# A change to a kernel

A Trainium2 kernel in raw Bass. Each change is traced through the code before it is run; then its result is given, and at the end why.

## The inputs

From the reference program:

~~~python
kernel_name = 'mk_decoder_preln_d1_seqx_r4_2e1123'
~~~

The reference program's inputs, by name, type and shape:

~~~text
x: float32 [32, 112, 256]
ctx_1024: float32 [32, 375, 256]
mask_BxSxS2_ik1: int32 [32, 112, 375]
L0_attn_norm1_w: float32 [256]
L0_attn_Wq: float32 [256, 256]
L0_attn_Wk: float32 [256, 256]
L0_attn_Wv: float32 [256, 256]
L0_attn_beta_w: float32 [256, 1]
L0_attn_beta_b: float32 [1]
L0_attn_Wo: float32 [256, 256]
L0_attn_alpha_logit: float32 [256]
L0_attn_norm2_w: float32 [256]
L0_attn_w_gate: float32 [256, 512]
L0_attn_w_up: float32 [256, 512]
L0_attn_w_down: float32 [512, 256]
L0_xattn_wq: float32 [256, 256]
L0_xattn_wk: float32 [256, 256]
L0_xattn_wv: float32 [256, 256]
L0_xattn_w_out: float32 [256, 256]
L0_ffn_gate_w: float32 [6, 256]
L0_ffn_gate_b: float32 [6]
L0_ffn_ew1: float32 [6, 256, 256]
L0_ffn_ew2: float32 [6, 256, 256]
L0_ffn_ew3: float32 [6, 256, 256]
L0_ffn_fc1: float32 [256, 256]
L0_ffn_fc2: float32 [256, 256]
L0_ffn_fc3: float32 [256, 256]
~~~

## The kernel

This version passes the check below. Parts that the changes do not touch are left out, as marked.

~~~python
from contextlib import ExitStack
import numpy as np
import concourse.bass as bass
from concourse import mybir
ALU = mybir.AluOpType
ACT = mybir.ActivationFunctionType
F32 = mybir.dt.float32
F32R = mybir.dt.float32r
BF16 = mybir.dt.bfloat16
I32 = mybir.dt.int32
AX = mybir.AxisListType.X
P = 128
B, T, D = 32, 112, 256
S2 = 375
HEADS, HD = 16, 16
FF = 512
NE, EW = 6, 256
GB = 4
G = B // GB
GT = GB * T
DC = D // P
FC = FF // P
KC = 3
KP = S2 // KC
S2E = S2 + 1
HPG = DC * (NE + 1)
# ... lines 27 to 33 stand in the diff
ROWS = 3 * 2 * HD
STAGES = 4
RB = 3
ROUNDS = (B - 3) // RB
DENSE = (3, 7)
HPB = 4
LN_EPS, RMS_EPS = 1e-5, 1e-6
M_SUNEG, M_LE, M_B1, M_BT = 0, 1, 2, 3
N_MASKS = 4 + len(LEVELS)
def shape_constants():
    t = np.arange(T)
    row, col = t[:, None], t[None, :]
    masks = np.zeros((T, N_MASKS, T), np.float32)
    masks[:, M_SUNEG] = np.where(col > row, -1.0, 0.0)
    masks[:, M_LE] = row <= col
    for n, b in enumerate((1,) + LEVELS):
        quarter = (row // (2 * b) == col // (2 * b)) & (row % (2 * b) >= b) & (col % (2 * b) < b)
        if b == 1:
            masks[:, M_B1] = quarter
        masks[:, M_BT + n] = quarter.T
    keep = np.ones((P, GT), np.float32)
    keep[:, ::T] = 0.0
    return {"masks": masks, "ident": np.eye(P, dtype=np.float32), "keep": keep}
def decoder_layer(nc, io, out):
    with ExitStack() as ctx:
        def sb_in(scope):
            return lambda name, shape, dt=F32: scope.enter_context(nc.sbuf_tensor(name, shape, dt))
        def sem(name):
            return ctx.enter_context(nc.semaphore(name))
        sb = sb_in(ctx)
        psum = ctx.enter_context(nc.psum_tensor("psum", [P, 8, 512], F32))
        bank = [psum[:, i, :] for i in range(8)]
        x = sb("x_res", [T, B, D])
        ident = sb("ident_sb", [P, P])
        pcol = sb("pcol", [P, 4, DC])
        alpha = sb("alpha", [P, 2, DC])
        betab = sb("betab", [T, 2])
        gateb = sb("gateb", [T, NE])
        half = sb("neg_half", [T, 2, GB])
        xwq = sb("xwq_sb", [P, DC, D])
        xwo = sb("xwo_sb", [P, DC, D])
        router = sb("router_sb", [P, DC, NE])
        stage = sb("stage", [P, STAGES, DC, EW])
        stats = sb("stats", [T, GB, 6])
        mv = sb("mv", [T, GB, 2])
        rs = sb("rs", [T, 2, GB])
        small = sb("small", [T, 6, GB])
        with ExitStack() as scope:
            w1 = sb_in(scope)
            masks = w1("masks_sb", [T, N_MASKS, T])
            keep = w1("keep_sb", [P, GT])
            decay = w1("decay", [P, DC, GT])
            wparts = {}
            for name, chunks, width in (("q", DC, D), ("k", DC, D), ("v", DC, D), ("o", DC, D)):
                wparts[name] = tuple(w1(f"w{name}_{part}", [P, chunks, width], F32R) for part in ("hi", "lo"))
            wbeta = w1("wbeta", [T, D])
            xn = w1("xn", [T, GB, D])
            h = w1("h", [T, GB, D])
            hThi = w1("hThi", [P, DC, GT], F32R)
            hTlo = w1("hTlo", [P, DC, GT], F32R)
            blogit = w1("blogit", [T, GB])
            bjunk = w1("bjunk", [T, 2, D])
            qT = w1("qT", [P, DC, GT])
            va = w1("va", [P, DC, GT])
            vs = w1("vs", [P, DC, GT])
            kt = w1("kt", [T, GB, D])
            kT = w1("kT", [P, DC, GT])
            vt = w1("vt", [T, GB, D])
            negT = w1("negT", [T, GB, T])
            cT = w1("cT", [T, len(LEVELS), GB, T])
            tri = w1("tri", [T, GB, T])
            triT = w1("triT", [T, GB, T])
            xq = w1("xq", [T, GB, T])
            aT = w1("aT", [T, GB, T])
            y = w1("y", [T, GB, D])
            oThi = w1("oThi", [P, DC, GT], F32R)
            oTlo = w1("oTlo", [P, DC, GT], F32R)
            h2n = w1("h2n", [T, GB, D])
            for name, chunks, width in (("gate", DC, FF), ("up", DC, FF), ("down", FC, D)):
                wparts[name] = tuple(w1(f"w{name}_{part}", [P, chunks, width], F32R) for part in ("hi", "lo"))
            h2Thi = w1("h2Thi", [P, DC, GT], F32R)
            h2Tlo = w1("h2Tlo", [P, DC, GT], F32R)
            x1 = w1("x1", [T, GB, D])
            sg = w1("sg", [P, 2, GT])
            hid = w1("hid", [P, 2, GT])
            hidhi = w1("hidhi", [P, FC, GT], F32R)
            hidlo = w1("hidlo", [P, FC, GT], F32R)
        with ExitStack() as scope:
            w2 = sb_in(scope)
            for name in ("xk", "xv"):
                wparts[name] = tuple(w2(f"w{name}_{part}", [P, DC, D], F32R) for part in ("hi", "lo"))
            ctxT = w2("ctxT", [P, DC, S2])
            chi = w2("chi", [P, DC, S2E], F32R)
            clo = w2("clo", [P, DC, S2E], F32R)
            maskq = w2("maskq", [T, S2], I32)
            maskk = w2("maskk", [KP, KC, T], I32)
            biasq = w2("biasq", [T, RB, S2])
            flagk = w2("flagk", [KP, RB, KC, T], BF16)
            negbig = w2("negbig", [KP, KP], BF16)
            h2 = w2("h2", [T, D])
            h2T = w2("h2T", [P, DC, T])
            qhi = w2("qhi", [P, DC, T], F32R)
            qlo = w2("qlo", [P, DC, T], F32R)
            khi = w2("khi", [P, DC, S2E], F32R)
            klo = w2("klo", [P, DC, S2E], F32R)
            smax = w2("smax", [T, 2, PPC, DC])
            junk = w2("junk", [T, 2, S2])
            w2("gap_a", [HEADS, S2E])
            negm = w2("negm", [HEADS, T], F32R)
            qst, kst, vaug = {}, {}, {}
# ... lines 144 to 152 stand in the diff
            onT = w2("onT", [P, DC, T])
        with ExitStack() as scope:
            w3 = sb_in(scope)
            h3 = w3("h3", [T, GB, D])
            h3hi = w3("h3hi", [P, DC, GT], F32R)
            h3lo = w3("h3lo", [P, DC, GT], F32R)
            ehi = [w3("ehi0", [P, NE + 1, DC, EW], F32R)]
            sg3 = w3("sg3", [P, 2, GT])
            rhi = w3("rhi", [P, DC, NE], F32R)
            rlo = w3("rlo", [P, DC, NE], F32R)
            ehi += [w3(f"ehi{i}", [P, NE + 1, DC, EW], F32R) for i in (1, 2)]
            elo = [w3(f"elo{i}", [P, NE + 1, DC, EW], F32R) for i in range(3)]
            logit = w3("logit", [T, GB, NE])
            prob = w3("prob", [T, GB, NE])
            cmp1 = w3("cmp1", [T, GB, NE, NE])
            rank = w3("rank", [T, GB, NE])
            wsum = w3("wsum", [T, GB, 1])
            gate = w3("gate", [T, GB, NE])
            hid3 = w3("hid3", [P, 2, GT])
            hid3hi = w3("hid3hi", [P, 2, DC, GT], F32R)
            hid3lo = w3("hid3lo", [P, 2, DC, GT], F32R)
        apart = {nc.gpsimd.engine: sem("pool_waited"), nc.vector.engine: sem("dve_waited")}
        names = """x_in0 x_in w_in2 router_in c_in c_in2 masks_in setup_pool setup_act setup_dve alpha_t alpha_d w_hi w_lo
            bn1 var1 rs1 xn1 h1 blog ht_ps ht_hi ht_lo q_ps k_ps v_ps q_sb va_sb v_scan tanh_b ksq kscale_a root_b kscale_b kscale_c kscale
            kt_sb kT_ps vt_ps kT_sb vt_sb gram_ps aq_ps negs cmask tri0a tri0 aT_sb
            xps xsb tps_t tps_tt tri_up triT_up y_ps y_sb oT_ps oT_hi oT_lo wo_ps x1_sb x1_sq rms_a rms x_plus h2_sb h2t_ps h2t_hi h2t_lo
            g_ps u_ps silu hid hid_hi hid_lo down_ps x_mlp""".split()
        s = {n: sem(n) for n in names + [f"stage{i}" for i in range(STAGES)]}
        s2 = {n: sem("c_" + n) for n in """cleared ctx_in c_hi c_lo mask_in ready bn flags stat rs h hT_ps hT_sb q_ps q_hi q_lo k_ps k_hi k_lo v01_ps v_ps v_sb qst0 qst1 qst2 kst0 kst1 kst2
            max_ps smax mt_ps negm negm_in sc_ps exp pv_done pv_sb ot_ps rden on onT_ps onT_sb wo_ps x_new""".split()}
        s3 = {n: sem("e_" + n) for n in """bn stat rs h ht_ps ht_hi ht_lo lg_ps logit ex prob cmp rank sel wsum gate g_ps u_ps silu hid hid_hi hid_lo d_ps x_new x_out r_hi r_lo w_hi w_lo""".split()}
        block = ctx.enter_context(nc.Block())
        def cols(j, width=T):
            return slice(j * width, (j + 1) * width)
        def pair(stack, n):
            return stack[:, n % PPC, n // PPC]
        def head(stack, hd):
            return pair(stack[:, hd % 2], hd // 2)
        def both(stack, n):
            return stack[:, :, n % PPC, n // PPC]
        def down_bank(e):
            return 0 if e < NE else 6
        def ht3_banks(g):
            return 4 if isinstance(g, int) and g == 0 else 2
        def max_bank(row, hd):
            return (2, 6)[hd % 2] if is_row(row, 0) else 4 + hd % 2
        def over_rows(mask):
            return masks[:, mask, :].unsqueeze(1).broadcast_to([T, GB, T])
        def wait_apart(eng, semaphore, value):
            eng.wait_ge(semaphore, value)
            eng.sem_inc(apart[eng.engine], 1)
        def ahead(t, par, rows):
            return t + (par + rows) // RB, (par + rows) % RB
        def filled(stack, t):
            return {"kst": 48, "qst": 96}[stack] * (t + 1)
        def split_weights():
            pieces = []
            for name, arg, norm in (("q", "L0_attn_Wq", 0), ("k", "L0_attn_Wk", 0), ("v", "L0_attn_Wv", 0), ("o", "L0_attn_Wo", None),
                                    ("gate", "L0_attn_w_gate", 1), ("up", "L0_attn_w_up", 1)):
                src = io[arg].rearrange("(c p) n -> p c n", p=P)
                for n in range(src.shape[2] // D):
                    pieces.append((src[:, :, cols(n, D)], [w[:, :, cols(n, D)] for w in wparts[name]], norm))
            src = io["L0_attn_w_down"].rearrange("(c p) n -> p c n", p=P)
            for n in range(FC // DC):
                pieces.append((src[:, cols(n, DC)], [w[:, cols(n, DC)] for w in wparts["down"]], None))
            for name, arg in (("xk", "xwk"), ("xv", "xwv")):
                pieces.append((io[arg].rearrange("(c p) n -> p c n", p=P), [w[:] for w in wparts[name]], None))
            return pieces
        pieces = split_weights()
        PIECES = len(pieces)
        READY = {"v": 3, "o": 4, "down": PIECES - 2, "xk": PIECES - 1, "xv": PIECES}
        def mlp_bank(m, alone):
            return 0 if alone and m % 2 == 0 else 4
        def is_row(b, row):
            return isinstance(b, int) and b == row
        @block.sync
        def _(sp):
            def load_x(g, done):
                sp.dma_start(x[:, g * GB:(g + 1) * GB, :], io["x"][g * GB:(g + 1) * GB].rearrange("b t d -> t b d")).then_inc(s[done], 16)
            def load_piece(k):
# ... lines 233 to 260 left out
            def load_masks(t, par):
# ... lines 262 to 266 left out
                sp.dma_start(maskk[:], io["maskT"][bass.ds(b, 1)].rearrange("a (c p) q -> p (a c) q", p=KP)).then_inc(ready, 16)
# ... lines 268 to 317 left out
        def _(pool):
# ... lines 319 to 344 left out
            def stack_constants():
# ... lines 346 to 348 left out
                for part in (chi, clo):
                    nc.gpsimd.memset(part[:, :, S2:S2E].bitcast(F32), 0.0)
                nc.gpsimd.tensor_scalar(negbig[:], ident[0:KP, 0:KP], -BIG, None, ALU.mult).then_inc(s2["ready"], 1)
# ... lines 352 to 385 left out
            def mask_bias(t, par):
                b = t * RB + par
                if not isinstance(b, int) or b >= RB:
                    pool.wait_ge(s2["sc_ps"], SLOTS * (b - RB + 1))
# ... lines 390 to 423 left out
            for k in range(3 * (NE + 1)):
                n = PIECES + k
                if k == 0:
                    pool.wait_ge(s2["pv_done"], SLOTS * (B - 1) + PROBS)
# ... lines 428 to 436 left out
        def _(pe):
# ... lines 438 to 478 left out
            def gate(p, m, alone=False):
                if m == 0:
                    pe.wait_ge(s["h2t_lo"], p + 1)
                elif not alone:
                    pe.wait_ge(s["silu"], FC * p + m)
                elif m >= 2:
# ... lines 485 to 605 left out
            pe.nop().then_inc(s2["pv_done"], PROBS)
            def project_k(t, par, m):
# ... lines 608 to 612 left out
                split_products(bank[DENSE[m]][:, 0:S2E], zip(weight_cols("xk", m), chunks_of((chi, clo)))).then_inc(s2["k_ps"], 1)
# ... lines 614 to 627 left out
            def project_v(t, par, part):
                f = t * RB + par
                if part == 0:
                    pe.wait_ge(s2["q_lo"], f + 1)
                elif isinstance(f, int) and f < 2:
                    pe.wait_ge(s2["k_lo"], DC * f + 1)
                else:
                    pe.wait_ge(s2["x_new"], f - 2)
                for c3 in ((0, 1), (2,))[part]:
                    keys = [(chi[:, c, cols(c3, KP)], clo[:, c, cols(c3, KP)]) for c in range(DC)]
                    mm = split_products(bank[DENSE[1 - part]][0:KP, cols(c3 % 2, D)], zip(keys, chunks_of(wparts["xv"])))
                mm.then_inc(s2[("v01_ps", "v_ps")[part]], 1)
            def row_max(t, par, heads):
                n = t * RB + par
                for hd in heads:
                    if hd == 0:
                        pe.wait_ge(s2[f"qst{par}"], filled("qst", t))
                        pe.wait_ge(s2[f"kst{par}"], filled("kst", t))
                        if not is_row(n, 0):
                            pe.wait_ge(s2["negm"], n)
                    if hd >= 2:
                        pe.wait_ge(s2["smax"], HEADS * n + hd - 1)
                    pe.matmul(bank[max_bank(n, hd)][0:T, 0:S2E], head(qst[par][0:ROWS], hd), pair(kst[par][0:ROWS], hd // 2), start=True, stop=True).then_inc(s2["max_ps"], 1)
            def transpose_max(t, par):
                n = t * RB + par
                pe.wait_ge(s2["smax"], HEADS * (n + 1))
                pe.transpose(bank[5][0:HEADS, 0:T], smax[:].rearrange("q e h m -> q (e h m)"), ident[0:T, 0:T]).then_inc(s2["mt_ps"], 1)
            def mask_scores(t, par, q):
                b = t * RB + par
                if q == 0:
                    pe.wait_ge(s2["negm_in"], 16 * (b + 1))
                    pe.wait_ge(s2["flags"], b + 1)
                pe.wait_ge(s2["exp"], SLOTS * b + q + 1)
                flags = flagk[:, par, q // HPB, :].unsqueeze(1).broadcast_to([KP, HPB, T])
                pe.matmul(bank[q % 3][0:KP, 0:GT], negbig[:], flags, start=True, stop=False, skip_group_check=True)
            def score(t, par, q, i):
                n = HPB // 2 * (q % HPB) + i
                mm = pe.matmul(bank[q % 3][0:KP, cols(i, 2 * T)], pair(kst[par], n)[:, cols(q // HPB, KP)], both(qst[par], n), start=False, stop=True, skip_group_check=True)
                if i == HPB // 2 - 1:
                    mm.then_inc(s2["sc_ps"], 1)
            def weighted_values(t, par, q):
                b = t * RB + par
                c3 = q // HPB
                if q == 0 and not is_row(b, 0):
                    pe.wait_ge(s2["pv_sb"], b)
                pe.wait_ge(s2["exp"], SLOTS * b + q + 4)
                for i in range(HPB):
                    hd = HPB * (q % HPB) + i
                    row = 2 * HD * i
                    mm = pe.matmul(bank[6][row:row + 2 * HD, cols(hd // HPB)], vaug[par][:, c3, hd], pr[q % PROBS][:, i],
                                   start=q == 0, stop=c3 == KC - 1, skip_group_check=True)
                mm.then_inc(s2["pv_done"], 1)
            def transpose_o(t, par):
                p = t * RB + par
                pe.wait_ge(s2["pv_sb"], p + 1)
                if isinstance(p, int) and p >= B - 3:
                    pe.wait_ge(s2["v_sb"], 2 * B)
                    pe.wait_ge(s2["x_new"], p)
                else:
                    pe.wait_ge(s2["k_lo"], DC * (p + 3) + 1)
                for g4 in range(HPB):
                    mm = pe.transpose(bank[DENSE[0]][0:T, cols(g4, P)], pv[:, cols(g4)], ident[:])
                mm.then_inc(s2["ot_ps"], 1)
            def transpose_on(t, par):
                p = t * RB + par
                pe.wait_ge(s2["on"], p + 1)
                for c in range(DC):
                    mm = pe.transpose(bank[DENSE[0]][:, cols(c)], on[:].rearrange("q h d -> q (h d)")[:, cols(c, P)], ident[0:T, 0:T])
                mm.then_inc(s2["onT_ps"], 1)
            def project_out(t, par):
                p = t * RB + par
                pe.wait_ge(s2["onT_sb"], p + 1)
                for c in range(DC):
                    mm = pe.matmul(bank[DENSE[0]][0:T, 0:D], onT[:, c], xwo[:, c], start=c == 0, stop=c == DC - 1)
                mm.then_inc(s2["wo_ps"], 1)
            def step(t, par, first=False, following=2):
                prev, nxt, far = ahead(t, par, -1), ahead(t, par, 1), ahead(t, par, 2)
                for q in range(SLOTS):
                    mask_scores(t, par, q)
                    score(t, par, q, 0)
                    if following >= 1 and q < HEADS // 2:
                        row_max(*nxt, (2 * q,))
# ... lines 710 to 719 stand in the diff
                        transpose_o(*prev)
                    if q == 4 and following >= 2:
                        transpose_h(*far)
                    if q == 5 and not first:
                        transpose_on(*prev)
                    if q == 6 and following >= 2:
                        project_q(*far)
                    if q == 7 and not first:
                        project_out(*prev)
                    if q == 8 and following >= 1:
                        transpose_max(*nxt)
                    if q == 8 and following == 0:
                        transpose_group(0)
                    if q == 8 and following >= 2:
                        project_v(*far, 0)
                        project_v(*far, 1)
            def route(g, n):
                j, (hp, rp), c = n // (3 * DC), ((h3hi, rhi), (h3hi, rlo), (h3lo, rhi))[n // DC % 3], n % DC
                mm = pe.matmul(bank[2][0:T, cols(j, NE)], hp[:, c, cols(j)], rp[:, c], start=n % (3 * DC) == 0, stop=n % (3 * DC) == 3 * DC - 1)
                if n == GB * 3 * DC - 1:
                    mm.then_inc(s3["lg_ps"], 1)
            def half_expert(g, e, m, w):
                it = DC * e + m
                b0, done, left = ((4, "g_ps", "silu"), (6, "u_ps", "hid"))[w]
                if e == 0 and m == 0 and w == 0:
                    pe.wait_ge(s3["ht_lo"], g + 1)
                    pe.wait_ge(s3["r_lo"], 1)
                if m == 0:
                    pe.wait_ge(s3["w_lo"], 3 * e + w + 1)
                if it >= 2:
                    pe.wait_ge(s3[left], HPG * g + it - 1)
                elif w == 1 and m == 0 and not (isinstance(g, int) and g == 0):
                    pe.wait_ge(s3["x_new"], (NE + 1) * g)
                parts = [(wp[w][:, e, c, cols(m, P)], hp[:, c]) for wp, hp in ((ehi, h3hi), (elo, h3hi), (ehi, h3lo)) for c in range(DC)]
                for n, (wp, hp) in enumerate(parts):
                    mm = pe.matmul(bank[b0 + it % 2][:, 0:GT], wp, hp, start=n == 0, stop=n == len(parts) - 1)
                    if n == len(parts) - 1:
                        mm.then_inc(s3[done], 1)
                    if e == 0:
                        route(g, (2 * m + w) * len(parts) + n)
            def expand(g, e):
                for m in range(DC):
                    for w in range(2):
                        half_expert(g, e, m, w)
            def contract(g, e):
                pe.wait_ge(s3["w_lo"], 3 * e + 3)
                pe.wait_ge(s3["hid_lo"], HPG * g + DC * (e + 1))
                if 1 <= e < NE:
                    pe.wait_ge(s3["x_new"], (NE + 1) * g + e)
                for j in range(GB):
                    parts = [(hp[:, e % 2, c, cols(j)], wp[2][:, e, c]) for hp, wp in ((hid3hi, ehi), (hid3hi, elo), (hid3lo, ehi)) for c in range(DC)]
                    for n, (hp, wp) in enumerate(parts):
                        mm = pe.matmul(bank[down_bank(e) + j // 2][0:T, cols(j % 2, D)], hp, wp, start=n == 0, stop=n == len(parts) - 1)
                mm.then_inc(s3["d_ps"], 1)
            def transpose_group(g):
                pe.wait_ge(s3["h"], g + 1)
                if not (isinstance(g, int) and g == 0):
                    pe.wait_ge(s3["logit"], g)
                transpose_in(h3, ht3_banks(g), ht3_banks(g) + 1, s3["ht_ps"])
            def experts(g, ahead):
                if not (isinstance(g, int) and g == 0):
                    expand(g, 0)
                for e in range(1, NE + 1):
                    expand(g, e)
                    contract(g, e - 1)
                    if ahead and e == FRONT + 1:
                        transpose_group(g + 1)
                contract(g, NE)
            pe.wait_ge(s["w_lo"], READY["xv"])
            project_k(0, 0, 0)
            pe.wait_ge(s["x1_sb"], G)
            project_k(0, 0, 1)
            transpose_h(0, 0)
            transpose_h2(G - 1)
            project_q(0, 0)
            gate_up(G - 1, 0)
            project_v(0, 0, 0)
            project_v(0, 0, 1)
            gate_up(G - 1, 1)
            gate(G - 1, 2, alone=True)
            row_max(0, 0, range(0, 2))
            up(G - 1, 2, alone=True)
            row_max(0, 0, range(2, 4))
            gate(G - 1, 3, alone=True)
            row_max(0, 0, range(4, 6))
            up(G - 1, 3, alone=True)
            row_max(0, 0, range(6, 8))
            project_k(0, 1, 0)
            row_max(0, 0, range(8, 10))
            project_k(0, 1, 1)
            row_max(0, 0, range(10, 12))
            mlp_down(G - 1, range(0, GB // 2))
            row_max(0, 0, range(12, 14))
            mlp_down(G - 1, range(GB // 2, GB))
            row_max(0, 0, range(14, HEADS))
            transpose_h(0, 1)
            project_q(0, 1)
            pe.wait_ge(s["x_mlp"], G)
            transpose_max(0, 0)
            project_v(0, 1, 0)
            project_v(0, 1, 1)
            project_k(0, 2, 0)
            project_k(0, 2, 1)
            pe.wait_ge(s2["ready"], 2)
            for par in range(RB):
                step(0, par, first=par == 0)
            with pe.Fori(1, ROUNDS) as t:
                for par in range(RB):
                    step(t, par)
            for par in range(RB):
# ... lines 830 to 836 stand in the diff
            half_expert(0, 0, 1, 0)
            transpose_on(ROUNDS + 1, 1)
            half_expert(0, 0, 0, 1)
            project_out(ROUNDS + 1, 1)
            half_expert(0, 0, 1, 1)
            experts(0, True)
            with pe.Fori(1, G - 1) as g:
                experts(g, True)
            experts(G - 1, False)
        @block.scalar
        def _(act):
            act.dma_start(ident[:], io["ident"]).then_inc(s["c_in"], 16)
            for n, name in enumerate(("L0_attn_norm1_w", "L0_attn_norm2_w", "L0_attn_alpha_logit")):
                act.dma_start(pcol[:, n, :], io[name]).then_inc(s["c_in"], 16)
            act.wait_ge(s["c_in"], 16 * 4)
            nc.scalar.activation(pcol[:, 3, :], pcol[:, 2, :], ACT.Tanh, scale=0.5).then_inc(s["alpha_t"], 1)
            def high_weights(k):
                act.wait_ge(s[f"stage{k % STAGES}"], 16 * (k // STAGES + 1))
                (hi, _), norm = pieces[k][1:]
                if norm is None:
                    last = nc.scalar.copy(hi, stage[:, k % STAGES])
                else:
                    for c in range(DC):
                        last = nc.scalar.activation(hi[:, c], stage[:, k % STAGES, c], ACT.Copy, scale=pcol[:, norm, c:c + 1])
                last.then_inc(s["w_hi"], 1)
            def high_h1(g):
                act.wait_ge(s["ht_ps"], g + 1)
                nc.scalar.copy(hThi[:], psum[:, 2:4, 0:GT]).then_inc(s["ht_hi"], 1)
            def copy_q1(g):
                act.wait_ge(s["q_ps"], g + 1)
                nc.scalar.copy(qT[:], psum[:, 2:4, 0:GT]).then_inc(s["q_sb"], 1)
            def high_h2(p):
                act.wait_ge(s["h2t_ps"], p + 1)
                nc.scalar.copy(h2Thi[:], psum[:, 4:6, 0:GT]).then_inc(s["h2t_hi"], 1)
            def silu1(p, m, alone=False):
                act.wait_ge(s["g_ps"], FC * p + m + 1)
                if m >= 2:
                    act.wait_ge(s["hid"], FC * p + m - 1)
                nc.scalar.activation(sg[:, m % 2], bank[mlp_bank(m, alone)][:, 0:GT], ACT.Silu).then_inc(s["silu"], 1)
            def high_hidden1(p, m):
                act.wait_ge(s["hid"], FC * p + m + 1)
                nc.scalar.copy(hidhi[:, m], hid[:, m % 2]).then_inc(s["hid_hi"], 1)
            def scale_values(g):
                act.wait_ge(s["vt_ps"], g + 1)
                for j in range(GB):
                    last = nc.scalar.activation(vt[:, j], bank[4 + j // 2][0:T, cols(j % 2, D)], ACT.Copy, scale=small[:, 1, j:j + 1])
                last.then_inc(s["vt_sb"], 1)
            def squares(g):
                act.wait_ge(s["x1_sb"], g + 1)
                for j in range(GB):
                    last = nc.scalar.activation(h2n[:, j], x1[:, j], ACT.Square, accum_out=small[:, 5, j:j + 1])
                last.then_inc(s["x1_sq"], 1)
            def scale_keys(g):
                act.wait_ge(s["k_ps"], g + 1)
                for j in range(GB):
                    last = nc.scalar.activation(kt[:, j], bank[4 + j // 2][0:T, cols(j % 2, D)], ACT.Square, accum_out=small[:, 2, j:j + 1])
                last.then_inc(s["ksq"], 1)
                copy_q1(g)
                act.wait_ge(s["kscale"], g + 1)
                act.wait_ge(s["ksq"], g + 1)
                for j in range(GB):
                    last = nc.scalar.activation(kt[:, j], bank[4 + j // 2][0:T, cols(j % 2, D)], ACT.Copy, scale=small[:, 4, j:j + 1])
                last.then_inc(s["kt_sb"], 1)
            def high_context(t, par):
                f = t * RB + par
                act.wait_ge(s2["ctx_in"], 16 * (f + 1))
                if not is_row(f, 0):
                    act.wait_ge(s2["v_ps"], f)
                nc.scalar.copy(chi[:, :, 0:S2], ctxT[:]).then_inc(s2["c_hi"], 1)
            def beta_tanh(g):
                act.wait_ge(s["blog"], GB * (g + 1))
                nc.scalar.activation(small[:, 0], blogit[:], ACT.Tanh, bias=betab[:, 1:2], scale=0.5).then_inc(s["tanh_b"], 1)
            def step(g, mlp=True, ahead=True):
                p = g - 1
                act.wait_ge(s["kT_ps"], g + 1)
                nc.scalar.copy(kT[:], psum[:, 2:4, 0:GT]).then_inc(s["kT_sb"], 1)
                if mlp:
                    squares(p)
                act.wait_ge(s["v_ps"], DC * (g + 1))
                for m in range(DC):
# ... lines 917 to 965 left out
            def high_k(t, par, m):
# ... lines 967 to 972 left out
                nc.scalar.copy(khi[:, m], bank[DENSE[m]][:, 0:S2E]).then_inc(s2["k_hi"], 1)
# ... lines 974 to 979 left out
            def copy_v(t, par, part):
                act.wait_ge(s2[("v01_ps", "v_ps")[part]], t * RB + par + 1)
                if part == 0:
                    nc.scalar.copy(vaug[par][:, 0:2, :, 0:HD], bank[DENSE[1]][0:KP, :].rearrange("k (c h d) -> k c h d", c=2, d=HD)).then_inc(s2["v_sb"], 1)
                else:
                    nc.scalar.copy(vaug[par][:, 2, :, 0:HD], bank[DENSE[0]][0:KP, 0:D].rearrange("k (h d) -> k h d", d=HD)).then_inc(s2["v_sb"], 1)
# ... lines 986 to 988 left out
            def exponentials(t, par, q):
                done = SLOTS * (t * RB + par) + q
                act.wait_ge(s2["sc_ps"], done + 1)
                act.wait_ge(s2["pv_done"], done + 1)
                nc.scalar.activation(pr[q % PROBS][:].rearrange("k i q -> k (i q)"), bank[q % 3][0:KP, 0:GT], ACT.Exp, scale=1.0 / HD ** 0.5).then_inc(s2["exp"], 1)
            def copy_pv(t, par):
                p = t * RB + par
                act.wait_ge(s2["pv_done"], SLOTS * (p + 1) + PROBS)
# ... lines 997 to 1009 left out
            def step(t, par, first=False, following=2, context=True):
                prev, nxt, far = ahead(t, par, -1), ahead(t, par, 1), ahead(t, par, 2)
                for q in range(SLOTS):
                    exponentials(t, par, q)
                    if q == 1 and not first:
                        copy_pv(*prev)
# ... lines 1016 to 1019 left out
                    if q == 5 and not first:
                        copy_on(*prev)
# ... lines 1022 to 1060 left out
            for par in range(RB):
                step(0, par, first=par == 0)
# ... lines 1063 to 1073 left out
            act.wait_ge(s2["sc_ps"], SLOTS * (B - 1))
# ... lines 1075 to 1107 left out
        def _(dve):
# ... lines 1109 to 1296 left out
            def low_k(t, par, m):
                dve.wait_ge(s2["k_hi"], DC * (t * RB + par) + m + 1)
                nc.vector.tensor_tensor(klo[:, m], bank[DENSE[m]][:, 0:S2E], khi[:, m].bitcast(F32), op=ALU.subtract).then_inc(s2["k_lo"], 1)
# ... lines 1300 to 1337 left out
            def step(t, par, first=False, following=2, norm=True):
                prev, nxt, far = ahead(t, par, -1), ahead(t, par, 1), ahead(t, par, 2)
                for q in range(SLOTS):
# ... lines 1341 to 1344 left out
                    if q == 4 and not first:
                        normalise_heads(*prev)
                    if q == 7 and following >= 2:
                        low_q(*far)
                    if q == 7 and not first:
                        add_row(*prev)
# ... lines 1351 to 1379 left out
            for par in range(RB):
                step(0, par, first=par == 0)
# ... lines 1382 to 1469 left out
def kernel(**inputs):
# ... lines 1471 to 1473 left out
    by_pair = (DC, PPC, 2, HD)
# ... lines 1475 to 1501 left out
~~~

## The check

Each version is built for the chip and then run in the instruction-level simulator with its race detector on. The run must end, and the outputs must be finite and agree with the reference within bounds. A version can fail by a data race, a semaphore race, a deadlock, NaN or inf, wrong values, a read of memory that it has not written, or a refusal by the build. The simulator fills memory that was never written with NaN and refuses most reads of bytes that still belong to an earlier tile.

## Change 1, to the kernel above

~~~diff
--- before.py
+++ after.py
@@ -27,7 +27,7 @@
 FRONT = 4
 LEVELS = (2, 4, 8, 16, 32, 64)
 SLOTS = KC * HEADS // 4
-PROBS = 4
+PROBS = 8
 BIG = float(2 ** 40)
 PAIRS = HEADS // 2
 PPC = PAIRS // DC
@@ -144,9 +144,13 @@
             for i in (0, 2, 1):
                 qst[i] = w2(f"qst{i}", [ROWS + 1, 2, PPC, DC, T], F32R)
                 kst[i] = w2(f"kst{i}", [ROWS + 1, PPC, DC, S2E], F32R)
-                w2(f"gap_k{i}", [P, PPC, DC, S2E])
+                if i == 0:
+                    pr = [w2(f"pr{n}", [KP, HPB, T]) for n in range(PROBS - 4)]
+                    w2("gap_k0", [P, PPC * DC * S2E - (PROBS - 4) * HPB * T])
+                else:
+                    w2(f"gap_k{i}", [P, PPC, DC, S2E])
                 vaug[i] = w2(f"vaug{i}", [KP, KC, HEADS, 2 * HD])
-            pr = [w2(f"pr{i}", [KP, HPB, T]) for i in range(PROBS)]
+            pr += [w2(f"pr{n}", [KP, HPB, T]) for n in range(PROBS - 4, PROBS)]
             pv = w2("pv", [P, HPB * T])
             rden = w2("rden", [T, HEADS, 1])
             on = w2("on", [T, HEADS, HD])
@@ -710,10 +714,12 @@
                     score(t, par, q, 1)
                     if following >= 1 and q < HEADS // 2:
                         row_max(*nxt, (2 * q + 1,))
-                    if q >= 2:
-                        weighted_values(t, par, q - 2)
-                    elif not first:
-                        weighted_values(*prev, SLOTS - 2 + q)
+                    if q % HPB == 1 and q > HPB:
+                        for earlier in range(q - HPB - 1, q - 1):
+                            weighted_values(t, par, earlier)
+                    elif q == 1 and not first:
+                        for earlier in range(SLOTS - HPB, SLOTS):
+                            weighted_values(*prev, earlier)
                     if q in (1, 2) and following >= 2 and not first:
                         project_k(*far, q - 1)
                     if q == 3 and not first:
@@ -830,7 +836,7 @@
                 step(ROUNDS, par)
             step(ROUNDS + 1, 0, following=1)
             step(ROUNDS + 1, 1, following=0)
-            for q in (SLOTS - 2, SLOTS - 1):
+            for q in range(SLOTS - HPB, SLOTS):
                 weighted_values(ROUNDS + 1, 1, q)
             half_expert(0, 0, 0, 0)
             transpose_o(ROUNDS + 1, 1)
~~~

### Trace

1. The diff, hunk by hunk.
- `PROBS = 8` replaces 4. It changes the prefill `pe.nop().then_inc(s2["pv_done"], PROBS)`, the slot index `pr[q % PROBS]` in `exponentials` and `weighted_values`, and the thresholds of `copy_pv` and of the wait at `k == 0`.
- `pr0..pr3` move into the front of the area of `gap_k0`, which shrinks. `pr4..pr7` take the old place of `pr`.
- PE `step` issues `weighted_values` in batches of four, at q = 5, at q = 9, and at q = 1 of the next row, where it took one per slot.
- The tail runs slots 8..11 after the last row, where it ran 10 and 11.

2. Constants: `SLOTS = KC * HEADS // 4` = 3*16/4 = 12, HPB = 4. The batch at q = 5 is range(0, 4), at q = 9 range(4, 8), and at q = 1 of the next row range(8, 12). Each of the 12 is issued once per row. Row 0 has `first`, so nothing runs at its q = 1. The tail covers 8..11 of row 31. Coverage is complete.

3. Does the `exp` semaphore still match? `mask_scores` waits for `SLOTS * b + q + 1`, and bank q % 3 needs the exponential of slot q-3. The numbers fit a prefill of 3, whose line is left out. `weighted_values` waits for `SLOTS * b + q + 4`, meaning the exponential of its own slot is done. Batching does not change these values.

4. Can the batching deadlock? Number the slots globally by d = 12b + q. `exponentials` waits for `pv_done` >= d+1. With prefill 8 this asks that d-7 weighted slots be complete.
- d = 8 needs slot 0, issued after score 5.
- d = 12 needs slots 0..4, issued after score 9, and slot 4 needs only exponential 4.
- d = 16 needs slots 0..8, issued after score 13.
- Score 13 needs exponential 10, and exponential 10 needs slots 0..2.

No cycle appears in the printed waits. `copy_pv(*prev)` on ACT comes after exponential 13 and waits for 12(p+1)+8, which the batch after score 13 supplies. The next slot 0 of bank 6 is at q = 5 and waits for `pv_sb` >= b. That line closes the bank 6 question.

5. Does the credit count match the buffer index? The index is `q % PROBS` with q local to the row.
- Row 0: q = 0..7 use pr[0]..pr[7], and q = 8..11 use pr[0]..pr[3].
- Row 1: q = 0..3 use pr[0]..pr[3] again.

With 4 buffers 12 % 4 = 0, so the local index ran on as a ring. With 8 buffers 12 % 8 = 4, so the ring breaks at each row. Between slot 8 and slot 12 the distance is only four slots, while the credit of `pv_done` allows eight.

6. Follow pr[0] through the row 0 to row 1 boundary.
- Exponential 8 (row 0, q = 8) waits for `pv_done` >= 9 and writes pr[0]. Slot 0 has then been read, so this write is fine.
- PE at q = 9 of row 0 issues slots 4..7, and `pv_done` reaches 8+8 = 16.
- Slot 8, the reader of that pr[0], is issued only in row 1 at q = 1, after score 13.
- Exponential 12 (row 1, q = 0) waits for `sc_ps` >= 13 and `pv_done` >= 13, and also writes pr[0]. Both can hold with `pv_done` = 16, before slot 8 has been issued.

7. Does anything else hold exponential 12 behind slot 8? ACT is in order, but no printed wait in its path to exponential 12 asks for `pv_done` above 16. The `exp` wait of slot 8 is >= 12, which only says that exponential 8 is done. PE's mask 13 needs `exp` >= 14, so it waits for exponential 10 and not for 12. Other ACT work between the exponentials is partly left out, but it cannot wait for slot 8's completion: slots 9..12 must be scored first, and the count of slot 8 is `pv_done` >= 17. If a hidden wait on that stood before exponential 12, score 13 would still be free to issue; none is visible. So the write of pr[0] by ACT and the read of pr[0] by the PE matmul are unordered.

8. The same for the neighbours: exponentials 13, 14 and 15 write pr[1], pr[2] and pr[3] with credits 14, 15 and 16, all met at 16, while slots 9, 10 and 11 are still to be read. Each of the 31 row boundaries repeats this. If ACT goes first, slot 8 multiplies row 1's probabilities by row 0's values, and the numbers are wrong too. The Trainium skill's overview, "The Big Picture", says engines run in parallel and are ordered by semaphores alone, so program position gives PE no claim here.

9. Space: the old `gap_k0` held 4*2*376 = 3008 words. The new one holds 4*448 = 1792 for `pr0..pr3` plus 3008-1792 = 1216. The later addresses are unchanged, and `pr4..pr7` take the same 1792 words as before. No overflow.

10. What overlies `pr0..pr3` in the third scope? Words before them in the second scope: about 10390 up to `negm`, then `qst0` 1792 and `kst0` 3008, so pr0 starts near word 15190 and pr3 ends near 16982. In the third scope `h3`, `h3hi`, `h3lo` make 2816, `ehi0` 3584, `sg3` 896, `rhi`/`rlo` 24, and `ehi1`, `ehi2` 7168, so `elo0` spans 14488..18072. It covers them. The loader waits at `k == 0` for `SLOTS * (B - 1) + PROBS`, i.e. 31 rows done, while row 31 still uses `pr`. The lines that write `elo0` and their later waits are left out, so this second hazard stays open.

11. In the first scope words 15190..16982 fall in `kT` and `vt`. PE waits for `x1_sb` >= G early and for `x_mlp` >= G before step 0, after attention has used them, so the first exponentials come later than those reads.

12. Weighing: no refusal by the build and no deadlock appears. The certain fault is the reuse of pr[0..3] across rows, first met between row 0 and row 1, with a write on ACT and a read on PE that nothing orders. The race detector is expected to report it before any output is compared; wrong values would be the second form. The `elo0` overlay is a later, possible race of the same kind.

Verdict before the run: it fails with a data race (chance of passing: 3 in 100).

### Result

The version failed with a data race.

~~~text
RaceCondition: Single-core race (core 0)
READ(pr0) without proper synchronization with prior op WRITE(pr0) which is Activation instruction #422, but this READ is only synchronized with Activation instructions through #420.
Prior Instruction I-6220 : ACT Activation wait:S[c_pv_done]>=13 out=[dt.float32@pr0_set:[[448, 125], [1, 448]]] in=[dt.float32@psum_set:[[4096, 125], [1, 448]], 0, 0.25, 0] func=ActivationFunctionType.Exp  update:S[c_exp]++1
Current Instruction I-2202 :  PE Matmult wait:S[c_exp]>=12 out=[dt.float32@psum_set+3072:[[4096, 32], [1, 112]]] in=[dt.float32@pr0_set:[[448, 125], [1, 112]], dt.float32@vaug0_set+1024:[[1536, 125], [1, 32]]] start_tensor_calc=False stop_tensor_calc=True tile_size=(128, 32) tile_position=(0, 0) 
~~~

## Trying a fix

Step 6: activation #422, on `pv_done` >= 13, is exponential 12; I-2202, on `exp` >= 12, reads `pr0` for slot 8. `PROBS` must divide 12: six does. Step 10's likely `elo0` overlay is avoided in `gap_k1`, beyond the third scope.

~~~diff
--- before.py
+++ after.py
@@ -28,5 +28,5 @@
 LEVELS = (2, 4, 8, 16, 32, 64)
 SLOTS = KC * HEADS // 4
-PROBS = 8
+PROBS = 6
 BIG = float(2 ** 40)
 PAIRS = HEADS // 2
@@ -145,7 +145,7 @@
                 qst[i] = w2(f"qst{i}", [ROWS + 1, 2, PPC, DC, T], F32R)
                 kst[i] = w2(f"kst{i}", [ROWS + 1, PPC, DC, S2E], F32R)
-                if i == 0:
+                if i == 1:
                     pr = [w2(f"pr{n}", [KP, HPB, T]) for n in range(PROBS - 4)]
-                    w2("gap_k0", [P, PPC * DC * S2E - (PROBS - 4) * HPB * T])
+                    w2("gap_k1", [P, PPC * DC * S2E - (PROBS - 4) * HPB * T])
                 else:
                     w2(f"gap_k{i}", [P, PPC, DC, S2E])
~~~

With six buffers, exponential d waits for slot d-6, its buffer's last reader, across rows too. The batches still run: exponential 10 needs slot 4, issued after score 9, and exponential 14 needs slot 8, issued after score 13. `gap_k1` keeps its 3008 words. It overlies `x1`, `sg`, `hid` and `hidhi`, whose last uses should precede `x_mlp` >= G. A left-out late reader there is the main risk, and it looks small. Chance of passing: 88 in 100.

The patched version passed the check.

The run confirms that the ring size and the credit now agree; the patched version was not run on a chip. "`PROBS` must divide 12" is too strict: it holds for the row-local index with a prefill as large as the ring. Avoiding `elo0` was a guess at left-out lines, and no run tested the move alone. The patch cures the fault and gives up two of eight buffers. Keeping eight, `exponentials` could wait for the boundary slots; no run tested that.

## Why change 1 failed

The deciding rule comes from the code: a row-local ring index agrees with a running credit of the same size only if the ring size divides the row. Before the change, 12 % 4 = 0, so the distance between two uses of a buffer equalled the credit across rows too. A chip would be harmed as well: the overview page says engines are ordered only through semaphores, and slot 8 could multiply row 1's probabilities by row 0's values (chip not run).

The trace in hindsight. Steps 5 and 6 decided it and hold. Step 8 is false in "while slots 9, 10 and 11 are still to be read" for exponentials 14 and 15: `copy_pv` after exponential 13 waits for 12 + 8 = 20, so exponentials 14 and 15 follow slots 10 and 11; only `pr[0]` and `pr[1]` race. Step 12's "reuse of pr[0..3]" as the unordered fault carries the same error. Step 11's "fall in `kT` and `vt`" is false: `vt` ends near 16804, so `pr3` also reaches into `negT`. Step 7's "cannot wait for slot 8's completion" is a guess about left-out lines; a wait for 17 before exponential 12 would not block score 13. Step 10's doubt, `elo0` over `pr`, stays open: the patched version moves `pr0` and `pr1` away from `elo0`, so its run neither confirms nor refutes it.

To carry over. When the number of rotating buffers changes, check that a loop-local index modulo that number still continues across iterations as the running semaphore credit assumes, and note which other waits at the boundary cover part of the buffers.
